# A change to a kernel

A Trainium2 kernel in Tile for eight cores. Each change is traced through the code before it is run; then its result is given, and at the end why.

## The inputs

From the reference program:

~~~python
kernel_name = 'mk_hybrid_d1_jaxref_r4_762c19'
~~~

The reference program's inputs, by name, type and shape, before any split over the cores:

~~~text
L0_attn_a_x: bfloat16 [8, 512, 256]
L0_attn_a_W_in: bfloat16 [256, 1160]
L0_attn_a_W_out: bfloat16 [512, 256]
L0_attn_a_dt_bias: bfloat16 [8]
L0_attn_a_A_log: bfloat16 [8]
L0_attn_a_D_skip: bfloat16 [8]
L0_attn_a_norm_weight: bfloat16 [512]
L0_attn_b_Wq: bfloat16 [256, 256]
L0_attn_b_Wk: bfloat16 [256, 256]
L0_attn_b_Wv: bfloat16 [256, 256]
L0_attn_b_Wb: bfloat16 [256, 8]
L0_attn_b_ln_w: bfloat16 [256]
L0_attn_b_ln_b: bfloat16 [256]
L0_ffn_w1_w: bfloat16 [1024, 256]
L0_ffn_w1_s: bfloat16 [1024]
L0_ffn_w2_w: bfloat16 [1024, 256]
L0_ffn_w2_s: bfloat16 [1024]
L0_ffn_h1_w: bfloat16 [1024, 1024]
L0_ffn_h1_s: bfloat16 [1024]
L0_ffn_h2_w: bfloat16 [1024, 1024]
L0_ffn_h2_s: bfloat16 [1024]
L0_ffn_w3_w: bfloat16 [256, 1024]
L0_ffn_w3_s: bfloat16 [256]
~~~

## The kernel

This version passes the check below.

~~~python
import math
import concourse.bass as bass
from concourse import mybir
BF = mybir.dt.bfloat16
F32 = mybir.dt.float32
ALU = mybir.AluOpType
ACT = mybir.ActivationFunctionType
AX = mybir.AxisListType
CORES = ("core_a", "core_b", "hbm")
GROUPS = [list(range(8))]
def input_shard_spec():
    return {
        "L0_attn_a_x": (CORES, None, None),
        "L0_ffn_w1_w": (CORES, None),
        "L0_ffn_w2_w": (CORES, None),
        "L0_ffn_h1_w": (CORES, None),
        "L0_ffn_h2_w": (CORES, None),
        "L0_ffn_w3_w": (None, CORES),
        "L0_ffn_w1_s": (CORES,),
        "L0_ffn_w2_s": (CORES,),
        "L0_ffn_h1_s": (CORES,),
        "L0_ffn_h2_s": (CORES,),
    }
class K:
    pass
def bc(ap, shape):
    return ap.to_broadcast(shape)
def kernel(tc, ins, outs):
    nc = tc.nc
    with (
        tc.tile_pool(name="const", bufs=1) as cp,
        tc.tile_pool(name="work", bufs=2) as wp,
        tc.tile_pool(name="ps", bufs=1, space=bass.MemoryType.PSUM) as pp,
    ):
        with tc.block(schedule_with_timeline_sim=True):
            _body(tc, nc, ins, outs, cp, wp, pp)
def _body(tc, nc, ins, outs, cp, wp, pp):
    V, S, G, T = nc.vector, nc.scalar, nc.gpsimd, nc.tensor
    I = {k.replace("L0_", ""): v[tuple(slice(None) for _ in v.shape)] for k, v in ins.items()}
    BANKS = {"ffn": 3, "A0": 1, "B0": 1, "A1": 1, "B1": 1, "s": 1}
    def ps(tag, name):
        return pp.tile([128, 512], F32, tag=tag, bufs=BANKS[tag], name=name)
    def tps(tag, name):
        return pp.tile([128, 8, 128], BF, tag=tag, bufs=BANKS[tag], name=name)
    wsrc = wp.tile([128, 2, 128], BF, name="wsrc", tag="u")
    V.memset(wsrc[:], 0.0)
    S.preload_act_table_set("natural_log_exp_and_others")
    x_bf = cp.tile([128, 4, 256], BF, name="x_bf")
    xv = I["attn_a_x"].rearrange("b (c p) d -> p (b c) d", p=128)
    for j in range(2):
        nc.sync.dma_start(out=x_bf[:, 2 * j:2 * j + 2], in_=xv[:, 2 * j:2 * j + 2])
    win = cp.tile([128, 2, 1160], BF, name="win")
    winv = I["attn_a_W_in"].rearrange("(k p) n -> p k n", p=128)
    nc.scalar.dma_start(out=win[:, :, 1024:1160], in_=winv[:, :, 1024:1160])
    nc.scalar.dma_start(out=win[:, :, 0:1024], in_=winv[:, :, 0:1024])
    wn = {}
    for nm, cols in (("w1", 256), ("w2", 256), ("h1", 1024), ("h2", 1024)):
        wn[nm] = wp.tile([128, cols], BF, name="n_" + nm, tag="Off") if cols == 1024 else cp.tile([128, cols], BF, name="n_" + nm)
        nc.sync.dma_start(out=wn[nm][:], in_=I["ffn_" + nm + "_w"])
        wn[nm + "s"] = cp.tile([128, 1], BF, name="s_" + nm)
        nc.sync.dma_start(out=wn[nm + "s"][:], in_=I["ffn_" + nm + "_s"].rearrange("(p o) -> p o", o=1))
    wn["w3"] = cp.tile([128, 2, 128], BF, name="n_w3")
    nc.sync.dma_start(out=wn["w3"][:], in_=I["ffn_w3_w"].rearrange("(m p) i -> p m i", p=128))
    wn["w3s"] = cp.tile([128, 2], BF, name="s_w3")
    nc.sync.dma_start(out=wn["w3s"][:], in_=I["ffn_w3_s"].rearrange("(m p) -> p m", p=128))
    alog = cp.tile([128, 8], BF, name="alog")
    nc.scalar.dma_start(out=alog[:], in_=I["attn_a_A_log"].partition_broadcast(128))
    dtb = cp.tile([128, 8], BF, name="dtb")
    nc.scalar.dma_start(out=dtb[:], in_=I["attn_a_dt_bias"].partition_broadcast(128))
    dsk = cp.tile([128, 8], BF, name="dsk")
    nc.sync.dma_start(out=dsk[:], in_=I["attn_a_D_skip"].partition_broadcast(128))
    wout_n = wp.tile([128, 4, 256], BF, name="wout_n", tag="Tb")
    nc.sync.dma_start(out=wout_n[:], in_=I["attn_a_W_out"].rearrange("(k p) n -> p k n", p=128))
    nw = cp.tile([128, 4], BF, name="nw")
    nc.sync.dma_start(out=nw[:], in_=I["attn_a_norm_weight"].rearrange("(k p) -> p k", p=128))
    wqkv = cp.tile([128, 2, 776], BF, name="wqkv")
    for lo, hi, nm in ((0, 256, "Wk"), (256, 264, "Wb"), (264, 520, "Wv"), (520, 776, "Wq")):
        nc.sync.dma_start(out=wqkv[:, :, lo:hi], in_=I["attn_b_" + nm].rearrange("(k p) n -> p k n", p=128))
    lnw = cp.tile([128, 256], BF, name="lnw")
    nc.sync.dma_start(out=lnw[:], in_=I["attn_b_ln_w"].partition_broadcast(128))
    lnb = cp.tile([128, 256], BF, name="lnb")
    nc.sync.dma_start(out=lnb[:], in_=I["attn_b_ln_b"].partition_broadcast(128))
    epsb = cp.tile([128, 1], F32, name="epsb")
    G.memset(epsb[:], 1e-5)
    ident = cp.tile([128, 128], BF, name="ident")
    G.memset(ident[:], 0.0)
    G.affine_select(out=ident[:], in_=ident[:], pattern=[[-1, 128]], compare_op=ALU.not_equal, fill=1.0, base=0, channel_multiplier=1)
    ones32 = cp.tile([128, 128], F32, name="ones32")
    G.memset(ones32[:], 1.0)
    utri = cp.tile([128, 128], F32, name="utri")
    G.affine_select(out=utri[:], in_=ones32[:], pattern=[[1, 128]], compare_op=ALU.is_ge, fill=0.0, base=0, channel_multiplier=-1)
    s3 = cp.tile([96, 32], BF, name="s3")
    G.memset(s3[:], 0.0)
    for m in range(3):
        G.affine_select(out=s3[:], in_=s3[:], pattern=[[-1, 32]], compare_op=ALU.not_equal, fill=1.0, base=-32 * m, channel_multiplier=1)
    freq = cp.tile([128, 16], F32, name="freq")
    for i in range(16):
        V.memset(freq[:, i:i + 1], float(10000.0 ** (-i / 16.0) / (2 * math.pi)))
    hpi = cp.tile([128, 1], F32, name="hpi")
    V.memset(hpi[:], 1.5707960)
    mhalf = cp.tile([128, 16], F32, name="mhalf")
    V.memset(mhalf[:], -0.5)
    maskneg = cp.tile([128, 128], BF, name="maskneg")
    G.memset(maskneg[:], 0.0)
    G.affine_select(out=maskneg[:], in_=maskneg[:], pattern=[[1, 128]], compare_op=ALU.is_ge, fill=-1e30, base=0, channel_multiplier=-1)
    def rstd_of(var_ap, name, stream):
        r = wp.tile([128, 1], F32, name="rs_" + name, tag="rs_" + stream)
        t = wp.tile([128, 1], F32, name="ve_" + name, tag="ve_" + stream)
        G.tensor_scalar(out=t[:], in0=var_ap, scalar1=1e-5, scalar2=None, op0=ALU.add)
        G.tensor_tensor(out=r[:], in0=t[:], in1=mhalf[:, 0:1], op=ALU.pow)
        return r
    def neg_mr(mean, r, name, stream):
        m = wp.tile([128, 1], F32, name="nm_" + name, tag="nm_" + stream)
        V.scalar_tensor_tensor(out=m[:], in0=mean, scalar=-1.0, in1=r, op0=ALU.mult, op1=ALU.mult)
        return m
    def ln_stats(src, name, stream):
        st = wp.tile([128, 6], F32, name="st_" + name, tag="st_" + stream)
        V.bn_stats(out=st[:], in_=src)
        mv = wp.tile([128, 2], F32, name="mv_" + name, tag="mv_" + stream)
        V.bn_aggr(out=mv[:], in_=st[:])
        return mv, rstd_of(mv[:, 1:2], name, stream)
    def norm_T(src, mean, r, name, stream, tag, pool=None):
        xn = wp.tile([128, 256], BF, name="xn_" + name, tag="xn_" + stream.replace("e", "f"))
        if pool is not None or stream == "e":
            V.tensor_scalar(out=xn[:], in0=src, scalar1=mean, scalar2=r, op0=ALU.subtract, op1=ALU.mult)
        else:
            S.activation(out=xn[:], in_=src, func=ACT.Identity, scale=r, bias=neg_mr(mean, r, name, stream)[:])
        p = tps(tag, "trp_" + name)
        for k in range(2):
            T.transpose(p[:, k, :], xn[:, k * 128:(k + 1) * 128], ident[:])
        if pool is not None:
            xT = pool.tile([128, 2, 128], BF, name="xT_" + name)
        else:
            xT = wp.tile([128, 2, 128], BF, name="xT_" + name, tag="xT_" + stream.replace("e", "f"))
        S.copy(out=xT[:], in_=p[:, 0:2, :])
        return xT
    def ln_T(src, name, stream, tag):
        mv, r = ln_stats(src, name, stream)
        return norm_T(src, mv[:, 0:1], r[:], name, stream, tag)
    mva = cp.tile([128, 4, 2], F32, name="mva")
    every = {}
    nblk = {"w1": 2, "w2": 2, "h1": 8, "h2": 8, "w3": 2}
    mine = {n: wp.tile([128, b * 128], BF, name="mine_" + n, tag="NT") if b == 8 else cp.tile([128, b * 128], BF, name="mine_" + n) for n, b in (("w12", 4), ("h1", 8), ("h2", 8), ("w3", 2))}
    for n, b in (("w12", 4), ("h1", 8), ("h2", 8), ("w3", 2)):
        every[n] = cp.tile([128, 8, b * 128], BF, name="ev_" + n)
    sf = {}
    WT = {}
    def scale_w(nm):
        src = wn[nm]
        if nm == "w3":
            for m in range(2):
                V.tensor_scalar_mul(out=src[:, m, :], in0=src[:, m, :], scalar1=sf[nm][:, m:m + 1])
        else:
            V.tensor_scalar_mul(out=src[:], in0=src[:], scalar1=sf[nm][:])
    def tr_w(dst, parts, tag):
        p = tps(tag, "wt_" + dst)
        o = 0
        for nm in parts:
            for j in range(nblk[nm]):
                s_ = wn[nm][:, j, :] if nm == "w3" else wn[nm][:, j * 128:(j + 1) * 128]
                T.transpose(p[:, o, :], s_, ident[:])
                o += 1
        WT[dst] = (p, o)
    def ev_w(dst):
        p, o = WT[dst]
        S.copy(out=mine[dst][:], in_=p[:, 0:o, :].rearrange("p a b -> p (a b)"))
    sz = [wp.tile([128, 512], BF, name=f"sz{c}", tag="kq", bufs=4) for c in range(4)]
    L = [wp.tile([128, 2, 4, 128], BF, name=f"L{c}", tag="PT", bufs=4) for c in range(4)]
    for nm in ("w1", "w2", "h1", "h2", "w3"):
        sf[nm] = cp.tile([128, 2 if nm == "w3" else 1], F32, name="sf_" + nm)
        G.tensor_scalar_mul(out=sf[nm][:], in0=wn[nm + "s"][:], scalar1=0.5 if nm == "w2" else 1.0)
    nwf = cp.tile([128, 4], F32, name="nwf")
    G.tensor_copy(out=nwf[:], in_=nw[:])
    wout = cp.tile([128, 4, 256], BF, name="wout")
    dskx = cp.tile([128, 8, 64], BF, name="dskx")
    G.tensor_copy(out=dskx[:], in_=bc(dsk[:].unsqueeze(2), [128, 8, 64]))
    dt = cp.tile([128, 4, 8], F32, name="dt")
    bcs = cp.tile([128, 4, 128], BF, name="bcs")
    rv = cp.tile([128, 4, 2, 2, 16], BF, name="rv")
    rw = cp.tile([128, 4, 2, 2, 16], BF, name="rw")
    cosd = cp.tile([128, 32, 16], BF, name="cosd")
    sind = cp.tile([128, 32, 16], BF, name="sind")
    edec = cp.tile([128, 32], F32, name="edec")
    etot = cp.tile([128, 32], F32, name="etot")
    wdec = cp.tile([128, 32], F32, name="wdec")
    etp = cp.tile([128, 4, 4], F32, name="etp")
    TT = cp.tile([96, 128], BF, name="TT")
    TN = cp.tile([96, 128], BF, name="TN")
    xT = []
    Sst = cp.tile([128, 4, 64], F32, name="Sst")
    Sbd = cp.tile([128, 4, 128], BF, name="Sbd")
    G.memset(Sbd[:], 0.0)
    res = cp.tile([128, 4, 256], F32, name="res")
    last_exp = [None]
    def decay(c, pars=(0, 1)):
        for par in pars:
            lp = ps("ffn", f"lp{c}{par}")
            for hp in range(4):
                q = c * 8 + hp * 2 + par
                T.matmul(lp[:, hp * 128:(hp + 1) * 128], bc(s3[:, q:q + 1], [96, 128]), TN[:], start=(hp == 0), stop=False)
            s3v = s3[:, c * 8:(c + 1) * 8].rearrange("p (a two) -> p a two", two=2)[:, :, par]
            T.matmul(lp[:], TT[:], bc(s3v.unsqueeze(2), [96, 4, 128]), start=False, stop=False)
            T.matmul(lp[:], ident[:], bc(maskneg[:].unsqueeze(1), [128, 4, 128]), start=False, stop=True)
            last_exp[0] = S.activation(out=L[c][:, par].rearrange("p a t -> p (a t)"), in_=lp[:], func=ACT.Exp)
    xs_d, br_d, bT_d = {}, {}, {}
    def mamba_x(c):
        A = f"A{c % 2}"
        xp = ps(A, f"xs{c}")
        for k in range(2):
            T.matmul(xp[:], xT[c][:, k, :], win[:, k, 512:1024], start=(k == 0), stop=(k == 1))
        xdt = wp.tile([128, 8, 64], BF, name=f"xdt{c}", tag="xdt")
        xpv = xp[:].rearrange("p (h n) -> p h n", h=8)
        V.tensor_tensor(out=xdt[:], in0=xpv, in1=bc(dt[:, c, :].unsqueeze(2), [128, 8, 64]), op=ALU.mult)
        xsk = wp.tile([128, 8, 64], BF, name=f"xsk{c}", tag="xsk")
        V.tensor_tensor(out=xsk[:], in0=xpv, in1=dskx[:], op=ALU.mult)
        xs_d[c] = (xdt, xsk)
    def mamba_rot(c, after_first=None):
        br = wp.tile([128, 2, 8, 64], BF, name=f"br{c}", tag="br")
        cc_ = bc(cosd[:, c * 8:(c + 1) * 8].unsqueeze(2), [128, 8, 2, 16])
        ss_ = bc(sind[:, c * 8:(c + 1) * 8].unsqueeze(2), [128, 8, 2, 16])
        t1 = wp.tile([128, 2, 8, 2, 16], BF, name=f"t1{c}", tag="t1")
        t2 = wp.tile([128, 2, 8, 2, 16], BF, name=f"t2{c}", tag="t2")
        for q in range(2):
            (G if c > 1 else V).tensor_tensor(out=t2[:, q], in0=ss_, in1=bc(rw[:, c, q].unsqueeze(1), [128, 8, 2, 16]), op=ALU.mult)
            G.tensor_copy(out=br[:, q, :, 32:64], in_=bc(bcs[:, c, q * 64 + 32:q * 64 + 64].unsqueeze(1), [128, 8, 32]))
        if after_first is not None:
            after_first()
        for q in range(2):
            V.tensor_tensor(out=t1[:, q], in0=cc_, in1=bc(rv[:, c, q].unsqueeze(1), [128, 8, 2, 16]), op=ALU.mult)
            V.tensor_tensor(out=br[:, q, :, 0:32], in0=t1[:, q].rearrange("p h e i -> p h (e i)"), in1=t2[:, q].rearrange("p h e i -> p h (e i)"), op=ALU.add)
        br_d[c] = br
    def mamba_T(c):
        br = br_d[c]
        tp = tps(f"B{c % 2}", f"btp{c}")
        for j in range(8):
            T.transpose(tp[:, j, :], br[:, j // 4, (j % 4) * 2:(j % 4) * 2 + 2, :].rearrange("p h n -> p (h n)"), ident[:])
        bT = wp.tile([128, 2, 4, 128], BF, name=f"bT{c}", tag="bT")
        bT_d[c] = (bT, tp)
    def mamba_bT(c):
        bT, tp = bT_d[c]
        (V.tensor_copy if c == 0 else S.copy)(out=bT[:].rearrange("p q a t -> p (q a) t"), in_=tp[:])
    def mamba_main(c):
        A, B = f"A{c % 2}", f"B{c % 2}"
        xdt, xsk = xs_d[c]
        br, bT = br_d[c], bT_d[c][0]
        M = wp.tile([128, 2, 4, 128], BF, name=f"M{c}", tag="M")
        scp = [ps((A, B)[par], f"sc{c}{par}") for par in range(2)]
        for hp in range(4):
            for par in range(2):
                rows = slice(64 * par, 64 * par + 64)
                T.matmul(scp[par][:, hp * 128:(hp + 1) * 128], bT[rows, 0, hp, :], bT[rows, 1, hp, :], start=True, stop=True)
        for par in range(2):
            V.tensor_tensor(out=M[:, par].rearrange("p a t -> p (a t)"), in0=scp[par][:], in1=L[c][:, par].rearrange("p a t -> p (a t)"), op=ALU.mult)
        if c > 0:
            cd = wp.tile([128, 8, 64], BF, name=f"cd{c}", tag="cd")
            G.tensor_tensor(out=cd[:], in0=br[:, 1], in1=bc(edec[:, c * 8:(c + 1) * 8].unsqueeze(2), [128, 8, 64]), op=ALU.mult)
            tp2 = tps("s", f"cdp{c}")
            for j in range(4):
                T.transpose(tp2[:, j, :], cd[:, 2 * j:2 * j + 2, :].rearrange("p h n -> p (h n)"), ident[:])
            cdT = wp.tile([128, 4, 128], BF, name=f"cdT{c}", tag="cdT")
            S.copy(out=cdT[:], in_=tp2[:, 0:4, :])
        yp = ps(A, f"y{c}")
        T.matmul(yp[:], ident[:], xsk[:].rearrange("p h n -> p (h n)"), start=True, stop=False)
        if c > 0:
            for hp in range(4):
                T.matmul(yp[:, hp * 128:(hp + 1) * 128], cdT[:, hp, :], Sbd[:, hp, :], start=False, stop=False)
        for h in range(8):
            T.matmul(yp[:, h * 64:(h + 1) * 64], M[:, h % 2, h // 2, :], xdt[:, h, :], start=False, stop=(h == 7))
        def state_up():
            xw = wp.tile([128, 8, 64], BF, name=f"xw{c}", tag="xw")
            G.tensor_tensor(out=xw[:], in0=xdt[:], in1=bc(wdec[:, c * 8:(c + 1) * 8].unsqueeze(2), [128, 8, 64]), op=ALU.mult)
            sp_ = ps("s", f"st{c}")
            for hp in range(4):
                T.matmul(sp_[:, hp * 128:(hp + 1) * 128], br[:, 0, 2 * hp:2 * hp + 2, :].rearrange("p h n -> p (h n)"),
                         xw[:, 2 * hp:2 * hp + 2, :].rearrange("p h n -> p (h n)"), start=True, stop=True)
            spv = sp_[:].rearrange("p (a n) -> p a n", a=4)
            if c > 0:
                V.tensor_tensor(out=Sst[:], in0=Sst[:], in1=bc(etp[:, c, :].unsqueeze(2), [128, 4, 64]), op=ALU.mult)
                V.tensor_add(out=Sst[0:64], in0=spv[0:64, :, 0:64], in1=Sst[0:64])
                V.tensor_add(out=Sst[64:128], in0=spv[64:128, :, 64:128], in1=Sst[64:128])
            else:
                V.tensor_copy(out=Sst[0:64], in_=spv[0:64, :, 0:64])
                V.tensor_copy(out=Sst[64:128], in_=spv[64:128, :, 64:128])
            G.tensor_copy(out=Sbd[0:64, :, 0:64], in_=Sst[0:64])
            G.tensor_copy(out=Sbd[64:128, :, 64:128], in_=Sst[64:128])
        if 0 < c < 3:
            state_up()
        g = wp.tile([128, 512], BF, name=f"g{c}", tag="g")
        V.tensor_tensor(out=g[:], in0=yp[:], in1=sz[c][:], op=ALU.mult)
        if c == 0:
            state_up()
        g2 = wp.tile([128, 512], BF, name=f"g2{c}", tag="ot")
        ssq = wp.tile([128, 1], F32, name=f"ssq{c}", tag="ssq")
        S.activation(out=g2[:], in_=g[:], func=ACT.Square, scale=1.0 / math.sqrt(512.0), accum_out=ssq[:])
        rr = rstd_of(ssq[:], f"rms{c}", "m")
        tp3 = tps(B, f"gtp{c}")
        for k in range(4):
            T.transpose(tp3[:, k, :], g[:, k * 128:(k + 1) * 128], ident[:])
        gT = wp.tile([128, 4, 128], BF, name=f"gT{c}", tag="gT")
        S.copy(out=gT[:], in_=tp3[:, 0:4, :])
        op = ps(A, f"op{c}")
        for k in range(4):
            T.matmul(op[:, 0:256], gT[:, k, :], wout[:, k, :], start=(k == 0), stop=(k == 3))
        V.scalar_tensor_tensor(out=res[:, c, :], in0=op[:, 0:256], scalar=rr[:], in1=x_bf[:, c, :], op0=ALU.mult, op1=ALU.add)
    def mamba(c):
        mamba_x(c)
        mamba_rot(c)
        mamba_T(c)
        mamba_bT(c)
        mamba_main(c)
    nwarm = [0]
    def warm(n):
        p = ps("s", f"warm{nwarm[0]}")
        nwarm[0] += 1
        for i in range(n):
            T.matmul(p[:], wsrc[:, 0, :], bc(wsrc[:, 1:2, :], [128, 4, 128]), start=True, stop=True)
    ET = mybir.EngineType
    with tc.manual_schedule(engines={ET.Activation, ET.PE, ET.DVE}):
        warm(12)
        for c in range(4):
            st = wp.tile([128, 6], F32, name=f"st_a{c}", tag="st_a")
            V.bn_stats(out=st[:], in_=x_bf[:, c, :])
            V.bn_aggr(out=mva[:, c, :], in_=st[:])
        lnv = cp.tile([128, 4], F32, name="lnv")
        ra = cp.tile([128, 4], F32, name="ra")
        S.activation(out=lnv[:], in_=mva[:, :, 1], func=ACT.Ln, bias=epsb[:])
        S.activation(out=ra[:], in_=lnv[:], func=ACT.Exp, scale=-0.5)
        xT += [norm_T(x_bf[:, c, :], mva[:, c, 0:1], ra[:, c:c + 1], f"a{c}", "a", "ffn", pool=cp) for c in range(4)]
        av = cp.tile([128, 8], F32, name="av")
        S.activation(out=av[:], in_=alog[:], func=ACT.Exp)
        dtu = cp.tile([128, 4, 8], F32, name="dtu")
        bcp = []
        for c in range(4):
            p = ps(("A0", "B0", "A1", "B1")[c], f"bcp{c}")
            bcp.append(p)
            for k in range(2):
                T.matmul(p[:, 0:136], xT[c][:, k, :], win[:, k, 1024:1160], start=(k == 0), stop=(k == 1))
            V.tensor_tensor(out=dtu[:, c, :], in0=p[:, 128:136], in1=dtb[:], op=ALU.add)
        scale_w("w1")
        scale_w("w2")
        sp = cp.tile([128, 32], F32, name="sp")
        dtu_f = dtu[:].rearrange("p c h -> p (c h)")
        dt_f = dt[:].rearrange("p c h -> p (c h)")
        V.scalar_tensor_tensor(out=sp[:], in0=dtu_f, scalar=-1.0, in1=dtu_f, op0=ALU.mult, op1=ALU.min)
        S.activation(out=sp[:], in_=sp[:], func=ACT.Exp)
        S.activation(out=sp[:], in_=sp[:], func=ACT.Ln, bias=1.0)
        tr_w("w12", ("w1", "w2"), "s")
        zp = {}
        def zmm(c):
            zp[c] = ps("ffn", f"zp{c}")
            for k in range(2):
                T.matmul(zp[c][:], xT[c][:, k, :], win[:, k, 0:512], start=(k == 0), stop=(k == 1))
        scale_w("h1")
        V.scalar_tensor_tensor(out=dt_f, in0=dtu_f, scalar=0.0, in1=sp[:], op0=ALU.max, op1=ALU.add)
        adt = cp.tile([128, 4, 8], F32, name="adt")
        V.tensor_tensor(out=adt[:], in0=dt[:], in1=bc(av[:].unsqueeze(1), [128, 4, 8]), op=ALU.mult)
        dpre = cp.tile([128, 4, 8], F32, name="dpre")
        V.memset(dpre[:, 0, :], 0.0)
        for c in range(1, 4):
            V.tensor_add(out=dpre[:, c, :], in0=dpre[:, c - 1, :], in1=dt[:, c - 1, :])
        adt_f = adt[:].rearrange("p c h -> p (c h)")
        ev_w("w12")
        for c in range(4):
            S.copy(out=bcs[:, c, :], in_=bcp[c][:, 0:128])
        bcv = bcs[:].rearrange("p c (q n) -> p (c q) n", q=2)[:, :, 0:32].rearrange("p cq (i e) -> p cq i e", e=2)
        rvf = rv[:].rearrange("p c q e i -> p (c q) e i")
        rwf = rw[:].rearrange("p c q e i -> p (c q) e i")
        G.tensor_copy(out=rvf[:, :, 0, :], in_=bcv[:, :, :, 0])
        G.tensor_copy(out=rvf[:, :, 1, :], in_=bcv[:, :, :, 1])
        G.tensor_copy(out=rwf[:, :, 0, :], in_=bcv[:, :, :, 1])
        G.tensor_scalar_mul(out=rwf[:, :, 1, :], in0=bcv[:, :, :, 0], scalar1=-1.0)
        cum = ps("s", "cum")
        T.matmul(cum[:, 0:32], utri[:], adt_f, start=True, stop=True)
        T.matmul(cum[:, 64:96], ones32[:], adt_f, start=True, stop=True)
        T.matmul(cum[:, 32:64], utri[:], dt_f, start=True, stop=False)
        T.matmul(cum[:, 32:64], ones32[:], dpre[:].rearrange("p c h -> p (c h)"), start=False, stop=True)
        cums = cp.tile([128, 96], F32, name="cums")
        scale_w("h2")
        V.tensor_copy(out=cums[:], in_=cum[:, 0:96])
        tl, th, tt = cums[:, 0:32], cums[:, 32:64], cums[:, 64:96]
        MAGIC = 12582912.0
        ang = wp.tile([128, 32, 16], F32, name="ang", tag="M")
        rnd = wp.tile([128, 32, 16], F32, name="rnd", tag="M")
        fs = wp.tile([128, 32, 16], F32, name="fs", tag="AU")
        fc = wp.tile([128, 32, 16], F32, name="fc", tag="AU")
        def rot_s(lo, hi):
            n = hi - lo
            V.tensor_tensor(out=ang[:, lo:hi], in0=bc(th[:, lo:hi].unsqueeze(2), [128, n, 16]), in1=bc(freq[:].unsqueeze(1), [128, n, 16]), op=ALU.mult)
            V.tensor_scalar(out=rnd[:, lo:hi], in0=ang[:, lo:hi], scalar1=MAGIC, scalar2=None, op0=ALU.add)
            V.scalar_tensor_tensor(out=fs[:, lo:hi], in0=rnd[:, lo:hi], scalar=-MAGIC, in1=ang[:, lo:hi], op0=ALU.add, op1=ALU.subtract)
        def rot_c(lo, hi):
            V.tensor_scalar(out=rnd[:, lo:hi], in0=ang[:, lo:hi], scalar1=0.25, scalar2=MAGIC, op0=ALU.add, op1=ALU.add)
            V.scalar_tensor_tensor(out=fc[:, lo:hi], in0=rnd[:, lo:hi], scalar=-MAGIC, in1=ang[:, lo:hi], op0=ALU.add, op1=ALU.subtract)
        def rot_rest():
            n = 24
            thr = bc(th[:, 8:32].unsqueeze(2), [128, n, 16])
            fr = bc(freq[:].unsqueeze(1), [128, n, 16])
            G.tensor_tensor(out=ang[:, 8:32], in0=thr, in1=fr, op=ALU.mult)
        def rot_rest2():
            V.tensor_scalar(out=rnd[:, 8:32], in0=ang[:, 8:32], scalar1=MAGIC, scalar2=None, op0=ALU.add)
            V.scalar_tensor_tensor(out=fs[:, 8:32], in0=rnd[:, 8:32], scalar=-MAGIC, in1=ang[:, 8:32], op0=ALU.add, op1=ALU.subtract)
            rot_c(8, 32)
        def sincos(lo, hi):
            S.activation(out=sind[:, lo:hi], in_=fs[:, lo:hi], func=ACT.Sin, scale=-6.283185)
            S.activation(out=cosd[:, lo:hi], in_=fc[:, lo:hi], func=ACT.Sin, scale=-6.283185, bias=hpi[:])
        wdec_i = cp.tile([128, 32], F32, name="wdec_i")
        tr_w("h1", ("h1",), "A1")
        S.preload_act_table_set("silu_and_others")
        ev_w("h1")
        rot_s(0, 8)
        rot_c(0, 8)
        rot_rest()
        sincos(0, 8)
        tsp = cp.tile([128, 96], BF, name="tsp")
        tr1 = cp.tile([128, 32], F32, name="tr1")
        V.tensor_copy(out=tsp[:, 0:32], in_=tl)
        V.tensor_tensor(out=tr1[:], in0=tl, in1=tsp[:, 0:32], op=ALU.subtract)
        V.tensor_copy(out=tsp[:, 32:64], in_=tr1[:])
        V.tensor_tensor(out=tsp[:, 64:96], in0=tr1[:], in1=tsp[:, 32:64], op=ALU.subtract)
        zmm(0)
        S.activation(out=sz[0][:], in_=zp[0][:], func=ACT.Silu)
        tr_w("h2", ("h2",), "B1")
        ev_w("h2")
        tpp = tps("s", "tpp")
        T.transpose(tpp[:96, 0, :], tsp[:], ident[:])
        def tn():
            V.tensor_copy(out=TT[:], in_=tpp[:96, 0, :])
            V.tensor_scalar_mul(out=TN[:], in0=tpp[:96, 0, :], scalar1=-1.0)
        mamba_rot(0, tn)
        G.tensor_tensor(out=wout[:], in0=wout_n[:], in1=bc(nwf[:].unsqueeze(2), [128, 4, 256]), op=ALU.mult)
        rot_rest2()
        for c in range(1, 4):
            zmm(c)
            S.activation(out=sz[c][:], in_=zp[c][:], func=ACT.Silu)
        sincos(8, 32)
        S.preload_act_table_set("exp_and_others")
        decay(0, (0,))
        V.tensor_tensor(out=wdec_i[:], in0=tl, in1=tt, op=ALU.subtract)
        mamba_T(0)
        mamba_x(0)
        decay(0, (1,))
        S.activation(out=wdec[:], in_=wdec_i[:], func=ACT.Exp)
        S.activation(out=edec[:], in_=tl, func=ACT.Exp, scale=-1.0)
        S.activation(out=etot[:], in_=tt, func=ACT.Exp, scale=-1.0)
        scale_w("w3")
        mamba_bT(0)
        tr_w("w3", ("w3",), "A1")
        ev_w("w3")
        with tc.high_priority():
            mamba_main(0)
    with tc.issue_after(last_exp[0].ins if hasattr(last_exp[0], "ins") else last_exp[0]), tc.manual_schedule(engines={ET.Activation}):
        for c in range(1, 4):
            decay(c)
        S.preload_act_table_set("gelu_and_others")
    etv = etot[:].rearrange("p (c a two) -> p c a two", c=4, two=2)
    G.tensor_copy(out=etp[0:64], in_=etv[0:64, :, :, 0])
    G.tensor_copy(out=etp[64:128], in_=etv[64:128, :, :, 1])
    onesb = cp.tile([128, 128], BF, name="onesb")
    G.memset(onesb[:], 1.0)
    negb = cp.tile([128, 128], BF, name="negb")
    G.memset(negb[:], -1.0)
    with tc.collective(replica_groups=GROUPS, shared_outs=[every[n][:] for n in ("w12", "h1", "h2", "w3")], sems=4) as cc:
        for i, n in enumerate(("w12", "h1", "h2", "w3")):
            cc.remote_dma_broadcast_einops(every[n][:], mine[n][:], remote_sem=cc.sems[i], repeat="R p f -> S p R f")
        for i, n in enumerate(("w12", "h1", "h2", "w3")):
            cc.wait_inc(cc.sems[i], 16, acquire=[every[n][:]])
    mP = cp.tile([128, 128], BF, name="mP")
    G.affine_select(out=mP[:], in_=onesb[:], pattern=[[1, 128]], compare_op=ALU.is_ge, fill=0.0, base=0, channel_multiplier=-1)
    G.affine_select(out=mP[:], in_=mP[:], pattern=[[-64, 2], [0, 64]], compare_op=ALU.is_ge, fill=0.0, base=0, channel_multiplier=1)
    blk = cp.tile([128, 128], BF, name="blk")
    G.affine_select(out=blk[:], in_=onesb[:], pattern=[[-16, 8], [0, 16]], compare_op=ALU.is_ge, fill=0.0, base=0, channel_multiplier=1)
    G.affine_select(out=blk[:], in_=blk[:], pattern=[[16, 8], [0, 16]], compare_op=ALU.is_ge, fill=0.0, base=15, channel_multiplier=-1)
    nblk16 = cp.tile([128, 128], BF, name="nblk16")
    G.tensor_scalar_mul(out=nblk16[:], in0=blk[:], scalar1=-1.0)
    mAU = cp.tile([128, 2, 128], BF, name="mAU")
    G.affine_select(out=mAU[:, 0, :], in_=nblk16[:], pattern=[[-1, 128]], compare_op=ALU.is_gt, fill=0.0, base=0, channel_multiplier=1)
    G.affine_select(out=mAU[:, 1, :], in_=nblk16[:], pattern=[[1, 128]], compare_op=ALU.is_gt, fill=0.0, base=0, channel_multiplier=-1)
    mOff = cp.tile([128, 128], BF, name="mOff")
    G.affine_select(out=mOff[:], in_=negb[:], pattern=[[-16, 8], [0, 16]], compare_op=ALU.is_ge, fill=0.0, base=-16, channel_multiplier=1)
    G.affine_select(out=mOff[:], in_=mOff[:], pattern=[[64, 2], [0, 64]], compare_op=ALU.is_ge, fill=0.0, base=63, channel_multiplier=-1)
    bd32 = cp.tile([128, 128], BF, name="bd32")
    G.affine_select(out=bd32[:], in_=onesb[:], pattern=[[-32, 4], [0, 32]], compare_op=ALU.is_ge, fill=0.0, base=0, channel_multiplier=1)
    G.affine_select(out=bd32[:], in_=bd32[:], pattern=[[32, 4], [0, 32]], compare_op=ALU.is_ge, fill=0.0, base=31, channel_multiplier=-1)
    i16 = cp.tile([128, 16], F32, name="i16")
    V.tensor_reduce(out=i16[:], in_=ident[:].rearrange("p (b j) -> p j b", b=8), axis=AX.X, op=ALU.add)
    i16b = cp.tile([128, 8, 16], BF, name="i16b")
    V.tensor_copy(out=i16b[:], in_=bc(i16[:].unsqueeze(1), [128, 8, 16]))
    dexp = cp.tile([128, 8], F32, name="dexp")
    G.memset(dexp[:], 0.5)
    zDS = cp.tile([128, 2, 128], BF, name="zDS")
    G.memset(zDS[:], 0.0)
    e12, eh1, eh2, ew3 = (every[n] for n in ("w12", "h1", "h2", "w3"))
    def hi():
        return tc.high_priority()
    def ffn(c, it, dst, tags=("ffn",), split=1):
        turn = [0]
        def fps(name):
            turn[0] += 1
            return ps(tags[turn[0] % len(tags)], name)
        with hi():
            nT = ln_T(res[:, c, :], f"f{it}{c}", "e" if it else "f", "ffn")
        h1T = wp.tile([128, 8, 128], BF, name=f"h1T{it}{c}", tag="h1T", bufs=3)
        for mg in range(2):
            pa, pb = fps(f"fa{it}{c}{mg}"), fps(f"fb{it}{c}{mg}")
            for w, p in ((0, pa), (1, pb)):
                for m in range(4):
                    for k in range(2):
                        T.matmul(p[:, m * 128:(m + 1) * 128], e12[:, mg * 4 + m, (w * 2 + k) * 128:(w * 2 + k + 1) * 128], nT[:, k, :], start=(k == 0), stop=(k == 1))
            th_ = wp.tile([128, 512], BF, name=f"th{it}{c}{mg}", tag="th")
            u = wp.tile([128, 512], BF, name=f"u{it}{c}{mg}", tag="u")
            with hi():
                S.activation(out=th_[:], in_=pa[:], func=ACT.Tanh, scale=0.5)
                V.scalar_tensor_tensor(out=u[:], in0=th_[:], scalar=1.0, in1=pa[:], op0=ALU.add, op1=ALU.mult)
                V.tensor_tensor(out=h1T[:, mg * 4:mg * 4 + 4, :].rearrange("p m t -> p (m t)"), in0=u[:], in1=pb[:], op=ALU.mult)
        cur = h1T
        for li, ew in enumerate((eh1, eh2)):
            nxt = wp.tile([128, 8, 128], BF, name=f"h{li}{it}{c}", tag=f"hT{li}")
            p = [fps(f"fc{li}{it}{c}{mg}") for mg in range(2)]
            for kh in range(2):
                for mg in range(2):
                    for m in range(4):
                        for k in range(kh * 4, kh * 4 + 4):
                            T.matmul(p[mg][:, m * 128:(m + 1) * 128], ew[:, mg * 4 + m, k * 128:(k + 1) * 128], cur[:, k, :],
                                     start=(m == 0 and k == 0), stop=(m == 3 and k == 7))
            for mg in range(2):
                with hi():
                    S.activation(out=nxt[:, mg * 4:mg * 4 + 4, :].rearrange("p m t -> p (m t)"), in_=p[mg][:], func=ACT.Gelu)
            cur = nxt
        n = 256 // split
        for j in range(split):
            p = fps(f"fd{it}{c}{j}")
            for k in range(8):
                T.matmul(p[:, 0:n], cur[:, k, :], ew3[:, k, j * n:(j + 1) * n], start=(k == 0), stop=(k == 7))
            with hi():
                V.tensor_add(out=dst[j] if split > 1 else dst, in0=p[:, 0:n], in1=res[:, c, j * n:(j + 1) * n])
    DS = cp.tile([128, 2, 128], F32, name="DS")
    state = [None]
    def delta(c):
        A, B = f"A{c % 2}", f"B{c % 2}"
        xT2 = ln_T(res[:, c, :], f"d{c}", "d", A)
        kb = ps(A, f"kb{c}")
        for k in range(2):
            T.matmul(kb[:, 0:264], xT2[:, k, :], wqkv[:, k, 0:264], start=(k == 0), stop=(k == 1))
        qv = ps(B, f"qv{c}")
        for k in range(2):
            T.matmul(qv[:, 256:512], xT2[:, k, :], wqkv[:, k, 264:520], start=(k == 0), stop=(k == 1))
        for g in range(2):
            for k in range(2):
                T.matmul(qv[:, g * 128:(g + 1) * 128], wqkv[:, k, 520 + g * 128:520 + (g + 1) * 128], xT2[:, k, :], start=(k == 0), stop=(k == 1))
        k2 = wp.tile([128, 256], F32, name=f"k2{c}", tag="k2")
        S.activation(out=k2[:], in_=kb[:, 0:256], func=ACT.Square)
        tb = wp.tile([128, 8], F32, name=f"tb{c}", tag="tb")
        S.activation(out=tb[:], in_=kb[:, 256:264], func=ACT.Tanh, scale=0.5)
        sc = wp.tile([128, 16], F32, name=f"sc_{c}", tag="sc_")
        V.tensor_scalar(out=sc[:, 8:16], in0=tb[:], scalar1=0.125, scalar2=0.125, op0=ALU.mult, op1=ALU.add)
        ksq = wp.tile([128, 8], F32, name=f"ksq{c}", tag="ksq")
        V.tensor_reduce(out=ksq[:], in_=k2[:].rearrange("p (h d) -> p h d", h=8), axis=AX.X, op=ALU.add)
        V.tensor_scalar(out=ksq[:], in0=ksq[:], scalar1=1e-24, scalar2=None, op0=ALU.max)
        V.reciprocal(out=ksq[:], in_=ksq[:])
        V.scalar_tensor_tensor(out=sc[:, 0:8], in0=sc[:, 8:16], scalar=4.0, in1=ksq[:], op0=ALU.mult, op1=ALU.mult)
        exk = wp.tile([128, 8], F32, name=f"exk{c}", tag="exk")
        exv = wp.tile([128, 8], F32, name=f"exv{c}", tag="exv")
        key_pow = G.tensor_tensor(out=exk[:], in0=sc[:, 0:8], in1=dexp[:], op=ALU.pow)
        rhs = wp.tile([128, 2, 8, 32], BF, name=f"rhs{c}", tag="rhs", bufs=4)
        V.tensor_tensor(out=rhs[:, 1], in0=kb[:, 0:256].rearrange("p (h d) -> p h d", h=8), in1=bc(exk[:].unsqueeze(2), [128, 8, 32]), op=ALU.mult)
        kq = wp.tile([128, 2, 2, 128], BF, name=f"kq{c}", tag="kq", bufs=4)
        S.copy(out=kq[:, :, 1, :], in_=qv[:, 0:256].rearrange("p (g t) -> p g t", g=2))
        khat = lambda rows, g: rhs[rows, 1, g * 4:g * 4 + 4, :].rearrange("p h d -> p (h d)")
        allp = slice(0, 128)
        tp = tps(A, f"khp{c}")
        for g in range(2):
            T.transpose(tp[:, g, :], khat(allp, g), ident[:])
        S.copy(out=kq[:, :, 0, :], in_=tp[:, 0:2, :])
        tv = wp.tile([128, 256], BF, name=f"tv{c}", tag="tv")
        S.activation(out=tv[:], in_=qv[:, 256:512], func=ACT.Tanh, scale=0.5)
        vv = wp.tile([128, 256], BF, name=f"vv{c}", tag="vv")
        V.scalar_tensor_tensor(out=vv[:], in0=tv[:], scalar=1.0, in1=qv[:, 256:512], op0=ALU.add, op1=ALU.mult)
        with tc.issue_after(key_pow.ins if hasattr(key_pow, "ins") else key_pow):
            G.tensor_tensor(out=exv[:], in0=sc[:, 8:16], in1=dexp[:], op=ALU.pow)
        G.tensor_tensor(out=rhs[:, 0], in0=vv[:].rearrange("p (h d) -> p h d", h=8), in1=bc(exv[:].unsqueeze(2), [128, 8, 32]), op=ALU.mult)
        PT = wp.tile([128, 8, 128], BF, name=f"PT{c}", tag="PT", bufs=4)
        AU = wp.tile([128, 8, 2, 128], BF, name=f"AU{c}", tag="AU")
        A16, U16 = AU[:, :, 0, :], AU[:, :, 1, :]
        Off = wp.tile([128, 8, 128], BF, name=f"Off{c}", tag="Off")
        hv = lambda t, r: t[:].rearrange("p (g r) t -> p g r t", g=2)[:, :, r, :]
        mk = lambda m: bc(m[:].unsqueeze(1), [128, 2, 128])
        for r0 in (0, 2):
            gps = {r0: ps(A, f"g{c}{r0}"), r0 + 1: ps(B, f"g{c}{r0 + 1}")}
            for g in range(2):
                for r in (r0, r0 + 1):
                    rows = slice(32 * r, 32 * r + 32)
                    T.matmul(gps[r][:, g * 256:(g + 1) * 256], kq[rows, g, 0, :], kq[rows, g].rearrange("p w t -> p (w t)"), start=True, stop=True,
                             tile_position=(32 * r, 0))
            for r in (r0, r0 + 1):
                gv = gps[r][:].rearrange("p (g w t) -> p g w t", g=2, w=2)
                ga = wp.tile([128, 2, 2, 128], BF, name=f"gs{c}{r}", tag="ga", bufs=3)
                S.copy(out=ga[:], in_=gv)
                gs = ga[:, :, 0, :]
                V.tensor_tensor(out=AU[:].rearrange("p (g r) w t -> p g r w t", g=2)[:, :, r], in0=bc(gs.unsqueeze(2), [128, 2, 2, 128]),
                                in1=bc(mAU[:].unsqueeze(1), [128, 2, 2, 128]), op=ALU.mult)
                V.tensor_tensor(out=hv(PT, r), in0=ga[:, :, 1, :], in1=mk(mP), op=ALU.mult)
                G.tensor_tensor(out=hv(Off, r), in0=gs, in1=mk(mOff), op=ALU.mult)
        with hi():
            delta_solve(c, A, B, rhs, khat, kq, PT, A16, U16, Off)
    def delta_solve(c, A, B, rhs, khat, kq, PT, A16, U16, Off):
        def jac(lhsT, R, base, name, tag):
            p = ps(tag, f"jac{c}_{name}")
            for h in range(8):
                T.matmul(p[:, h * 16:(h + 1) * 16], lhsT[:, h, :], R[:, h, :], start=True, stop=True)
            Rn = wp.tile([128, 8, 16], BF, name=f"R{c}_{name}", tag=f"jR{c % 2}", bufs=4)
            V.tensor_tensor(out=Rn[:].rearrange("p h j -> p (h j)"), in0=p[:, 0:128], in1=base[:].rearrange("p h j -> p (h j)"), op=ALU.add)
            return Rn
        A2 = wp.tile([128, 8, 128], BF, name=f"A2{c}", tag="M")
        for hh in range(2):
            ap_ = ps((A, B)[hh], f"ap{c}{hh}")
            for h in range(4):
                T.matmul(ap_[:, h * 128:(h + 1) * 128], U16[:, hh * 4 + h, :], A16[:, hh * 4 + h, :], start=True, stop=True)
            S.copy(out=A2[:, hh * 4:hh * 4 + 4, :].rearrange("p h t -> p (h t)"), in_=ap_[:])
        Rb = jac(A16, i16b, i16b, "b", A)
        R = Rb
        for it in range(7):
            R = jac(A2, R, Rb, it, B)
        Tb = wp.tile([128, 8, 8, 16], BF, name=f"Tb{c}", tag="Tb")
        blkv = blk[:].rearrange("p (b j) -> p b j", b=8)
        for hh in range(2):
            hs = slice(hh * 4, hh * 4 + 4)
            V.tensor_tensor(out=Tb[:, hs], in0=bc(R[:, hs, :].unsqueeze(2), [128, 4, 8, 16]), in1=bc(blkv.unsqueeze(1), [128, 4, 8, 16]), op=ALU.mult)
        Tv = lambda h: Tb[:, h].rearrange("p b j -> p (b j)")
        NT = wp.tile([128, 8, 128], BF, name=f"NT{c}", tag="NT")
        hview = lambda p: p.rearrange("p (w h d) -> p w h d", w=2, h=4)
        def offdiag(hh):
            np_ = ps(B, f"np{c}{hh}")
            for h in range(4):
                T.matmul(np_[:, h * 128:(h + 1) * 128], Off[:, hh * 4 + h, :], Tv(hh * 4 + h), start=True, stop=True)
            S.copy(out=NT[:, hh * 4:hh * 4 + 4, :].rearrange("p h t -> p (h t)"), in_=np_[:])
        offdiag(0)
        r0p = ps(A, f"r0p{c}")
        for h in range(8):
            T.matmul(hview(r0p[:, (h // 4) * 256:(h // 4) * 256 + 256])[:, :, h % 4, :], Tv(h), rhs[:, :, h, :], start=True, stop=True)
        R0 = wp.tile([128, 512], BF, name=f"R0{c}", tag="R0")
        S.copy(out=R0[:], in_=r0p[:])
        offdiag(1)
        U = [hview(R0[:, 0:256]), hview(R0[:, 256:512])]
        for it in range(3):
            for hh in range(2):
                p = ps((A, B)[hh], f"hor{c}_{it}{hh}")
                for h in range(4):
                    T.matmul(hview(p[:, 0:256])[:, :, h, :], NT[:, hh * 4 + h, :], U[hh][:, :, h, :], start=True, stop=True)
                Un = wp.tile([128, 256], BF, name=f"U{c}_{it}{hh}", tag=f"U{hh}{c % 2}", bufs=3)
                V.tensor_tensor(out=Un[:], in0=p[:, 0:256], in1=R0[:, hh * 256:hh * 256 + 256], op=ALU.add)
                U[hh] = hview(Un[:])
        tp4 = tps(A, f"wtp{c}")
        for g in range(2):
            T.transpose(tp4[:, g, :], U[g][:, 1].rearrange("p h d -> p (h d)"), ident[:])
        wT = wp.tile([128, 2, 128], BF, name=f"wT{c}", tag="wT")
        S.copy(out=wT[:], in_=tp4[:, 0:2, :])
        delta_out(c, A, B, U, wT, khat, kq, PT)
    def delta_out(c, A, B, U, wT, khat, kq, PT):
        Uh = wp.tile([128, 8, 32], BF, name=f"Uh{c}", tag="Uh")
        DSin = []
        for s in range(2):
            P = slice(64 * s, 64 * s + 64)
            prev = state[0]
            DSin.append(prev if prev is not None else zDS)
            if prev is not None:
                up = ps("s", f"up{c}{s}")
                for g in range(2):
                    T.matmul(up[:, g * 128:(g + 1) * 128], wT[:, g, :], prev[:, g, :], start=True, stop=True)
                for hh in range(2):
                    V.tensor_tensor(out=Uh[P, hh * 4:hh * 4 + 4], in0=U[hh][P, 0], in1=up[P, hh * 128:(hh + 1) * 128].rearrange("p (h d) -> p h d", h=4), op=ALU.subtract)
            else:
                for hh in range(2):
                    G.tensor_copy(out=Uh[P, hh * 4:hh * 4 + 4], in_=U[hh][P, 0])
            if c < 3 or s == 0:
                du = ps("s", f"du{c}{s}")
                for g in range(2):
                    T.matmul(du[:, g * 128:(g + 1) * 128], khat(P, g), (Uh[P, g * 4:g * 4 + 4, :] if prev is not None else U[g][P, 0]).rearrange("p h d -> p (h d)"), start=True, stop=True)
                duv = du[:, 0:256].rearrange("p (g v) -> p g v", g=2)
                if prev is None:
                    V.tensor_copy(out=DS[:], in_=duv)
                else:
                    V.tensor_add(out=DS[:], in0=duv, in1=DS[:])
                DSb = wp.tile([128, 2, 128], BF, name=f"DSb{c}{s}", tag="DSb", bufs=4)
                V.tensor_tensor(out=DSb[:], in0=DS[:], in1=bc(bd32[:].unsqueeze(1), [128, 2, 128]), op=ALU.mult)
                state[0] = DSb
        op = ps("s", f"do{c}")
        for s in range(2):
            P = slice(64 * s, 64 * s + 64)
            for g in range(2):
                T.matmul(op[P, g * 128:(g + 1) * 128], kq[:, g, 1, P], DSin[s][:, g, :], start=(g == 0), stop=False)
        for h in range(8):
            T.matmul(op[:, h * 32:(h + 1) * 32], PT[:, h, :], Uh[:, h, :], start=False, stop=(h == 7))
        mv, r = ln_stats(op[:, 0:256], f"o{c}", "o")
        t = wp.tile([128, 256], F32, name=f"ot{c}", tag="ot")
        V.scalar_tensor_tensor(out=t[:], in0=op[:, 0:256], scalar=mv[:, 0:1], in1=lnw[:], op0=ALU.subtract, op1=ALU.mult)
        G.tensor_tensor(out=res[:, c, :], in0=res[:, c, :], in1=lnb[:], op=ALU.add)
        V.scalar_tensor_tensor(out=res[:, c, :], in0=t[:], scalar=r[:], in1=res[:, c, :], op0=ALU.mult, op1=ALU.add)
    outv = outs[0].rearrange("b (c p) d -> c p b d", p=128)
    def final(c):
        fin = wp.tile([128, 256], BF, name=f"fin{c}", tag="fin")
        ev = wp.tile([128, 8, 256], BF, name=f"evo{c}", tag="evo")
        if c < 3:
            ffn(c, 1, fin[:])
        else:
            ffn(c, 1, [fin[:, 0:128], fin[:, 128:256]], tags=("ffn", "A0", "ffn", "B0", "ffn", "A1", "B1"), split=2)
        with tc.collective(replica_groups=GROUPS, shared_outs=[ev[:]], sems=1) as cc:
            cc.remote_dma_broadcast_einops(ev[:], fin[:], remote_sem=cc.sems[0], repeat="R p f -> S p R f")
            cc.wait_inc(cc.sems[0], 16, acquire=[ev[:]])
        nc.sync.dma_start(out=outv[c], in_=ev[:])
    for c in range(1, 4):
        mamba(c)
    for c in range(4):
        ffn(c, 0, res[:, c, :])
        with tc.high_priority(offset=max(tc.cur_priority - (0, 100, 200, 200)[c], 0)):
            delta(c)
    for c in range(4):
        final(c)
~~~

## The check

Each version is built for the chip and then run in the instruction-level simulator with its race detector on. The run must end, and the outputs must be finite and agree with the reference within bounds. A version can fail by a data race, a semaphore race, a deadlock, NaN or inf, wrong values, a read of memory that it has not written, or a refusal by the build. The simulator fills memory that was never written with NaN and refuses most reads of bytes that still belong to an earlier tile. Tile gives a tile its slot at its first write; tiles of one tag take their slots in the order in which the code first writes them, while other ready work may be reordered; a deadlock over slots is found when the kernel is built. The race detector takes semaphore waits and drains, with what follows from them, as order. Queue order serves between TensorE's matmuls and transposes, except in the row-tile case below; on another engine it does not order a compute instruction's write after an earlier compute instruction's read, whatever the distance. It also counts as data races, when nothing orders them, two engines on one PSUM bank and 32-partition quadrant, reads included; two matmuls from different row tiles of one tiling mode into one bank and quadrant; and two Pool instructions in which different Q7 cores both read or both write the same 16 partitions, the cores being counted from each operand's start partition. A wait on an engine's compute instruction covers its earlier compute instructions. Most reads of SBUF or PSUM bytes last written under another tensor's name are refused, padding included.

## Change 1, to the kernel above

~~~diff
--- before.py
+++ after.py
@@ -199,9 +199,12 @@
                 q = c * 8 + hp * 2 + par
                 T.matmul(lp[:, hp * 128:(hp + 1) * 128], bc(s3[:, q:q + 1], [96, 128]), TN[:], start=(hp == 0), stop=False)
             s3v = s3[:, c * 8:(c + 1) * 8].rearrange("p (a two) -> p a two", two=2)[:, :, par]
-            T.matmul(lp[:], TT[:], bc(s3v.unsqueeze(2), [96, 4, 128]), start=False, stop=False)
-            T.matmul(lp[:], ident[:], bc(maskneg[:].unsqueeze(1), [128, 4, 128]), start=False, stop=True)
+            T.matmul(lp[:], TT[:], bc(s3v.unsqueeze(2), [96, 4, 128]), start=False, stop=(c > 0))
+            if c == 0:
+                T.matmul(lp[:], ident[:], bc(maskneg[:].unsqueeze(1), [128, 4, 128]), start=False, stop=True)
             last_exp[0] = S.activation(out=L[c][:, par].rearrange("p a t -> p (a t)"), in_=lp[:], func=ACT.Exp)
+            if c > 0:
+                G.affine_select(out=L[c][:, par], in_=L[c][:, par], pattern=[[0, 4], [1, 128]], compare_op=ALU.is_ge, fill=0.0, base=0, channel_multiplier=-1)
     xs_d, br_d, bT_d = {}, {}, {}
     def mamba_x(c):
         A = f"A{c % 2}"
~~~

### Trace

1. The diff has three parts, all inside `decay(c, pars)`.
 - The `TT` matmul now carries `stop=(c > 0)`.
 - The `ident`/`maskneg` matmul into `lp` (PSUM tag "ffn", one [128,512] F32 bank) runs only for c == 0.
 - For c = 1..3 a Pool `affine_select` rewrites `L[c][:, par]` in place (bf16 SBUF, tag "PT", bufs=4). No tile, tag or semaphore is added.

2. PSUM group. For c = 0 the order is four `TN` matmuls, the first with `start=True`, then `TT` with stop False, then the mask with stop True, as before. For c = 1, 2, 3 and each par, the first `TN` matmul clears the bank's bits. The other three write disjoint 128-column pieces whose bits are clear and so overwrite. `TT` then adds over all 512 columns and ends the group. The Trainium skill's PSUM page says clear bits overwrite and set bits accumulate, and that the last flag changes nothing on the chip. The group is well formed.

3. Select geometry. The operand is [128, 4, 128] with pattern `[[0, 4], [1, 128]]`, base 0, multiplier -1, so the predicate is t - p >= 0. At p = 0 all t are kept; at p = 64, t from 64 upward; at p = 127, only t = 127. `maskneg` uses the same `[[1, 128]]`, `is_ge`, -1, and put -1e30 at t < p. The kept set is identical and repeated over the four heads. Fill 0.0 equals the old exp(-1e30). No orientation fault.

4. Legality and order. Pool touches only SBUF here, never `lp`. A zero pattern step already occurs in `[[-64, 2], [0, 64]]`. Input and output are the same bytes, starting at partition 0, so each Q7 core keeps its own 16 partitions. The chain is ACT `Exp` writes `L`, Pool reads and writes `L`, DVE reads it in `V.tensor_tensor(out=M[:, par]..., in1=L[c][:, par]...)`. Tile tracks all three accesses by tile and places the waits.

5. Does the schedule close a cycle? The calls for c = 1..3 sit under `tc.issue_after(last_exp...)` and `manual_schedule(engines={ET.Activation})`. The manual order covers ACT only, and the edge is added on that instruction's engine, ACT. Pool work remains free. The select needs only its `Exp`, which in turn needs PE work and an "ffn" bank. The later reuse of tag "PT" by `PT{c}` waits for `L`'s readers, which `mamba(c)` produces; the select adds no backward dependency. No deadlock follows.

6. What does `Exp` now see at t < p? `TT` holds the split of `tl`, and `TN` its negative, so lp[p, t] = tl[p] - tl[t]. `adt` is dt times `av = exp(alog)`, both positive, and `cum[:, 0:32]` is its running sum down the partitions, so `tl` rises with p. For t >= p the exponent is at most 0. For t < p it is positive, largest at p = 127, t = 0: the sum of 127 terms of dt*A. Before, -1e30 was added ahead of the exponential, so this half never became large.

7. Does that stay under about 88.7, where fp32 and bf16 exp overflow? `dt` is softplus of a projection of a normalised x plus `dtb`. At a zero argument softplus is 0.693, and 127 * 0.693 is about 88.0 with A = 1. Spread in the argument raises the mean by convexity, and any head with A above 1 goes further; A = 2 gives about 176. The draws of `A_log`, `dt_bias` and `W_in` are not printed, so small values of dt cannot be excluded. For ordinary values, some heads overflow, and `S.activation(... func=ACT.Exp)` writes +inf into `L[c]`. The Trainium skill's activation page gives no clamp beyond the function's own saturation results.

8. Does the select erase it? It replaces t < p by 0.0, so if it is a true select, `M` sees finite numbers and the outputs remain right. A bf16 inf still stands in `L[c]` between `Exp` and select, though. An inf met on the way is a failure if the simulator watches instruction results. A select built from a product would give inf * 0 = NaN as well. Finite large values would be harmless either way.

9. Other uses: `wdec`, `edec` and `etot` take non-positive exponents and are untouched. c = 0 keeps its mask. `last_exp[0]` is still an ACT instruction.

10. Weighing: order, slots, PSUM flags and predicate all close. The only surviving fault is overflow of the unmasked upper half, first met in `decay(1)`. It depends on the input magnitudes and on a finiteness check of intermediates. The forecast is inf on the way, with a pass as the serious alternative if the values stay below 88 or the select hides them.

Verdict before the run: it produces NaN or inf (chance of passing: 40 in 100).

### Result

The version produced NaN or inf.

~~~text
concourse.bass_interp.WorkerFailure: Worker process crashed during simulation: 1 (exit code 1), 3 (exit code 1), 4 (exit code 1), 5 (exit code 1), 6 (exit code 1), 8 (exit code 1)
Worker 1 raised bass_rust.NonfiniteError: dt.float32@lp10_545_set:[[512, 128], [1, 512]]_acted has 16445 nonfinite elements, 25.09307861328125%
(The other workers' errors are in this exception's `raised`, and on stderr.)
~~~

## Trying a fix

Steps 6 and 7 found this: `lp10` is c=1, par=0, and the 16445 nonfinite of its 512 by 128 activated elements (25.09 percent) fit the unmasked t < p half. The repair must bound that half before `Exp`; a minimum with 0 leaves the kept half intact.

~~~diff
--- before.py
+++ after.py
@@ -203,4 +203,6 @@
             if c == 0:
                 T.matmul(lp[:], ident[:], bc(maskneg[:].unsqueeze(1), [128, 4, 128]), start=False, stop=True)
+            else:
+                V.tensor_scalar(out=lp[:], in0=lp[:], scalar1=0.0, scalar2=None, op0=ALU.min)
             last_exp[0] = S.activation(out=L[c][:, par].rearrange("p a t -> p (a t)"), in_=lp[:], func=ACT.Exp)
             if c > 0:
~~~

After the clamp every exponent is at most 0, so `Exp` gives at most 1 and the select zeroes t < p. The clamp reads and writes fp32 PSUM in place after the closed group, and Tile orders PE, DVE, ACT on the bank. No slot is added and all new edges run forward. The remaining risk is the in-place `affine_select`, whose output the failed run may not have reached, or a schedule shifted by six DVE instructions. Chance of passing: 86 in 100.

The patched version passed the check.

The run confirms that bounding the exponent before `Exp` is enough, and that the in-place `affine_select` and the group ended by `TT` pass in the simulator; the patched version was not run on a chip. The patch cures the fault and keeps the change. It gives up the direct step from PE to ACT: for c > 0 each `Exp` also waits for a Vector pass over the bank. `decay` holds no second place to mend.

## Why change 1 failed

Deciding rule, from the message: a non-finite activation result fails, even if a later instruction would overwrite it. The check looks at the activation's own result, before the Pool `affine_select` can replace anything. Before the change the `ident`/`maskneg` matmul protected these lines for every c: it added -1e30 ahead of the exponential, which then returned 0 at t < p.

On a chip the infs sit exactly where `fill=0.0` replaces them before `M` reads `L`, and no printed line shows harm, so only the checker objects (not run).

The trace in hindsight. The forecast was right, and by the real cause. Steps 6 and 7 decided it: the sign of tl[p] - tl[t] below the diagonal, and its size against the limit of exp. Step 7 rested partly on a guess, since the draws of `A_log`, `dt_bias` and `W_in` are not printed; the message settles that many exponents pass the limit. Step 8 left open whether the simulator watches intermediate results; it does watch an activation's own result. Step 8's other doubt, a select built from a product, stays open: the patched version hands the select finite values only, which either kind turns into 0. The run of the patched version bears out the closings on the PSUM group, the select's geometry, its order and the slots in steps 2 to 5, with one Vector instruction added between `TT` and `Exp`. One wording is wrong: step 10 speaks of the "unmasked upper half", but the half that overflows is t < p, which lies below the diagonal of lp[p, t].

To carry over. When a mask added before an exponential is moved to a select after it, work out the sign and size of the exponent in the masked half, because a checker that tests each activation's own result stops at the inf even if the select would erase it.
